# A change to a kernel

A Trainium2 kernel in raw Bass. Each change is traced through the code before it is run; then its result is given, and at the end why.

## The inputs

From the reference program:

~~~python
kernel_name = 'mk_gnn_resnorm_d2_gnn_r64_2f5480'
~~~

The reference program's inputs, by name, type and shape:

~~~text
x: float32 [50000, 128]
src: int32 [12500]
dst: int32 [12500]
edge_attr_128: float32 [12500, 128]
edge_type_8: int32 [12500]
L0_gnn_W_node: float32 [128, 128]
L0_gnn_b_node: float32 [128]
L0_gnn_W_edge: float32 [128, 128]
L0_gnn_b_edge: float32 [128]
L0_gnn_W_msg: float32 [128, 128]
L0_gnn_b_msg: float32 [128]
L1_gnn_W: float32 [2, 8, 128, 128]
L1_gnn_att_q: float32 [2, 128, 1]
L1_gnn_att_k: float32 [2, 128, 1]
L1_gnn_bias: float32 [2, 128]
~~~

## The kernel

This version passes the check below. Parts that the changes do not touch are left out, as marked.

~~~python
from contextlib import ExitStack
import concourse.bass as bass
from concourse import mybir
ALU = mybir.AluOpType
ACT = mybir.ActivationFunctionType
AX = mybir.AxisListType
F32 = mybir.dt.float32
BF16 = mybir.dt.bfloat16
I32 = mybir.dt.int32
U8 = mybir.dt.uint8
P = 128
EPS = 1e-5
SLOPE = 0.2
BIG = 1.0e30
SKIP = 1.0e6
G = 7
class Tally:
    def __init__(self, eng, sem):
        self.eng, self.sem, self.n = eng, sem, 0
    def of(self, ins):
        ins.then_inc(self.sem, 1)
        self.n += 1
        return ins
    def wait(self, n=None):
        self.eng.wait_ge(self.sem, self.n if n is None else n)
    def step(self, ins):
        self.of(ins)
        self.wait()
def graph_layers(nc, x, src, dst, ea, typ, w_node, b_node, w_edge, b_edge, w_msg, b_msg, w_rel, att_q,
                 att_k, bias, out):
    N, D = x.shape
    E = src.shape[0]
    R = w_rel.shape[1]
    TL = -(-E // P)
    NG = TL // G
    EP = P * TL
    QF, LAST = E // P, E % P
    GD = G * D
    HALVES = ((0, 512), (512, GD))
    SL = TL
    SC = SL // 2
    assert SL == 2 * SC
    FULL, REST = E // SL, E % SL
    assert D == P and TL % G == 0 and NG % 2 == 0 and QF == TL - 1 and 0 < LAST < P
    assert FULL == P - 1 and 0 < REST < SL
    BR = 10
    BC = N // P // BR
    BREM = N - BC * BR * P
    assert BREM <= P and (N // P) % BR == 0
    SLOTS = 3
    K_A = 3
    K_H = [K_A + NG, K_A + NG + 1 + 13]
    K_M = [K_H[0] + 1, K_H[1] + 2]
    K_E = [K_H[1], BC + 1]
    END = NG * (R - 1)
    TURN = [0] + [5 * g - 1 - max(0, g - NG + 3) for g in range(1, NG)]
    HA = 8
    N0 = (TURN[HA - 1] + 4, TURN[NG - 1] + 4)
    PIECES = 8
    STORE = [n + 2 * (PIECES - 1) for n in N0]
    SUMS = [STORE[0] + 5 + 4 * g for g in range(HA)]
    for g in range(HA, NG):
        SUMS.append(max(SUMS[-1] + 4, STORE[1] + 5, (g + 1) * (R - 1) + (4 if g < NG - 1 else 2)))
    SPARE = HA - 1
    SPREAD = [max(STORE[g >= HA], (g + 1) * (R - 1)) for g in range(NG - 1)]
    SPREAD.append(max(STORE[1], SUMS[SPARE]) + 1)
    REFILLS = [g for g in range(NG) if g != SPARE] + [SPARE]
    SLOTS_ALL = SUMS[-1] + 10
    CARRIES = ("keys", "turn", "turn", "max", None, "sum", "whole", None)
    W = 2 * BR + 2 * G
    XD, XS = 2 * BR, 2 * BR + G
    assert 0 < K_E[1] - K_M[1] < NG and SUMS[HA] > STORE[1] + 2
    x1_table = nc.dram_tensor("x1_table", (EP, D), F32).ap()
    h1_table = nc.dram_tensor("h1_table", (EP, D), F32).ap()
    typ_rows = nc.dram_tensor("typ_rows", (TL, P), U8).ap()
    same_rows = nc.dram_tensor("same_rows", (TL, P), U8).ap()
    alpha_rows = nc.dram_tensor("alpha_rows", (TL, P), F32).ap()
    with ExitStack() as ctx:
        def sb(name, shape, dt=F32):
            return ctx.enter_context(nc.sbuf_tensor(name, shape, dt))
        def sem(name):
            return ctx.enter_context(nc.semaphore(name))
        xs = sb("xs", [P, TL, D])
        ys = sb("ys", [P, TL, D])
        xd = sb("xd", [P, TL, D])
        work = sb("work", [P, 2, GD])
        stage = sb("stage", [P, SLOTS * BR * D])
        opT = sb("opT", [P, 2, GD])
        typB = sb("typB", [P, 2, GD], U8)
        sameB = sb("sameB", [P, 2, GD], U8)
        wr = sb("wr", [P, R, D])
        q8c = sb("q8c", [P, TL, R])
        q8r = sb("q8r", [TL, R, P])
        mixed = sb("mixed", [P, 2, P])
        identS = sb("identS", [P, P + 2])
        carryF = sb("carryF", [TL, TL])
        carryB = sb("carryB", [TL, TL])
        relu_row = sb("relu_row", [P, 2, P])
        turn = sb("turn", [P, P + 1])
        far = sb("far", [1, TL])
        hotE = sb("hot_edges", [P, TL, R], U8)
        wqk = sb("wqk", [P, 2, 2 * R])
        qk = sb("qk", [P, 2, 2])
        bcol = sb("bcol", [P, 8])
        first = sb("first", [P, 2])
        tail = sb("tail", [P, 1])
        skip = sb("skip", [P, 1])
        keep = sb("keep", [TL, 2])
        epsc = sb("epsc", [P, 1])
        srcI = sb("srcI", [P, TL], I32)
# ... lines 111 to 124 left out
        ps_y = ctx.enter_context(nc.psum_tensor("ps_y", [P, 2, 1024], F32))
        ps_t = ctx.enter_context(nc.psum_tensor("ps_t", [P, 1024], F32))
        ps_k = ctx.enter_context(nc.psum_tensor("ps_k", [P, 512], F32))
        ps_s = ctx.enter_context(nc.psum_tensor("ps_s", [P, 512], F32))
# ... lines 129 to 137 left out
        def scr(n, width=1):
            return xd[:, S0 + n:S0 + n + width, :].rearrange("p a b -> p (a b)")
# ... lines 140 to 153 left out
        def slot(c):
            b = c % SLOTS
            return stage[:, b * BR * D:(b + 1) * BR * D].rearrange("p (r d) -> p r d", d=D)
        def grp(t, g):
            return t[:, g * G:g * G + G, :]
        def cols_of(t, g):
            return grp(t, g).rearrange("p a b -> p (a b)")
        def grpc(t, g):
            return t[:, g * G:g * G + G]
        def masked(n):
            return work[:, n % 3, :] if n % 3 < 2 else opT[:, 0, :]
        def alpha_home(g):
            return cols_of(xs, SPARE if g == NG - 1 else g)
        def back(t):
            return ps_s[:, t * P:(t + 1) * P] if t < 4 else ps_k[:, (t - 4) * P:(t - 3) * P]
        def wide(ap, n):
            return ap.unsqueeze(2).to_broadcast([ap.shape[0], ap.shape[1], n])
        def mid(ap, n):
            return ap.unsqueeze(1).to_broadcast([ap.shape[0], n, ap.shape[1]])
# ... lines 173 to 197 left out
        f_rows = [sem(f"f_rows{j}") for j in range(3)]
        f_q = [sem(f"f_q{j}") for j in range(2)]; f_qs = [sem(f"f_qs{j}") for j in range(2)]
# ... lines 200 to 222 left out
        BLOCKS = ((0, Q16), (Q16, QF))
        WHOLE = ((0, 112), (112, FULL))
        N_IDX = 4 + 3 + 3 + 3 + 3 + 2
        N_PAR = 15
        block = ctx.enter_context(nc.Block())
        @block.sync
        def _(sp):
            def load_rows(dest, v, s):
                for lo, hi in BLOCKS:
                    sp.dma_start(dest[lo:hi, :], v[lo * P:hi * P].rearrange("(t p) -> t p", p=P)).then_inc(s, 16)
                sp.dma_start(dest[QF:TL, 0:LAST], v[QF * P:E].unsqueeze(0)).then_inc(s, 16)
            def src_spread(g):
                if (g + 1) * GD <= E:
                    sp.dma_start(srcB, src_pad[:, g * GD:(g + 1) * GD].to_broadcast([P, GD])).then_inc(srcB_in, 16)
                    return
                real = E - g * GD
                sp.dma_start(srcB[:, 0:real], src_pad[:, g * GD:E].to_broadcast([P, real])).then_inc(srcB_in, 16)
                sp.dma_start(srcB[:, real:GD], src_pad[:, 0:GD - real].to_broadcast([P, GD - real])).then_inc(srcB_in, 16)
            def same_spread(n):
                g = n % NG
                sp.dma_start(sameB[:, n % 2, :], same_flat[:, g * GD:(g + 1) * GD].to_broadcast([P, GD])).then_inc(sameB_in[n % 2], 16)
            def typ_spread(n):
                g = n % NG
                sp.dma_start(typB[:, n % 2, :], typ_flat[:, g * GD:(g + 1) * GD].to_broadcast([P, GD])).then_inc(typB_in[n % 2], 16)
            def edges(c):
                t0_, t1_ = 2 * c * G, min(2 * (c + 1) * G, QF)
                sp.dma_start(ys[:, t0_:t1_, :], ea[t0_ * P:t1_ * P].rearrange("(t p) d -> p t d", p=P)).then_inc(ea_in[c], 16)
                if t1_ == QF:
                    sp.dma_start(ys[0:LAST, QF, :], ea[QF * P:E]).then_inc(ea_in[c], 16)
                    sp.dma_start(ys[LAST:P, QF, :], ea[0:P - LAST]).then_inc(ea_in[c], 16)
            def bulk_step(k):
                b = (k - 1) % SLOTS
                sp.wait_ge(b_norm2, k)
                sp.dma_start(o_bulk[:, (k - 1) * BR:k * BR, :], slot(b)).then_inc(bulk_out[b], 16)
                if k + SLOTS - 1 > BC:
                    return
                sp.wait_ge(bulk_out[b], 16 * ((k - 1) // SLOTS + 1))
                if k + SLOTS - 1 == BC:
                    sp.dma_start(slot(b)[0:BREM, 0, :], x[BC * BR * P:N]).then_inc(bulk_in[b], 16)
                    return
                c = k + SLOTS - 1
                sp.dma_start(slot(b), x_bulk[:, c * BR:(c + 1) * BR, :]).then_inc(bulk_in[b], 16)
# ... lines 265 to 300 left out
            for g in range(NG + 1):
# ... lines 302 to 309 left out
                if g:
                    sp.wait_ge(f_rows[0], g)
                    sp.dma_start(grp(x1_rows, g - 1), grp(xd, g - 1)).then_inc(tab_out[0][(g - 1) % 2], 16)
                    bulk_step(K_A + g - 1)
                if g == NG - 1:
                    sp.wait_ge(p_ready, 1)
                    sp.dma_start(wr[:], w_rel[0].rearrange("r f g -> f r g")).then_inc(w0_in, 16)
            def alpha_store(j, half):
                sp.wait_ge(s_alpha[j], half + 1)
                if half:
                    for g in range(HA):
                        sp.wait_ge(al_in[g], 16 * (j + 1))
                    sp.dma_start(alpha_rows, lg).then_inc(al_out, 16)
                else:
                    sp.dma_start(alpha_rows[0:HA * G, :], lg[0:HA * G, :]).then_inc(al_out, 16)
                sp.wait_ge(al_out, 16 * (2 * j + half + 1))
            def alpha_spread(j, g):
                if g < NG - 1:
                    sp.wait_ge(m_used[j], (g + 1) * (R - 1))
                else:
                    sp.wait_ge(g_mul[j], SPARE + 1)
                sp.dma_start(alpha_home(g), alpha_flat[:, g * GD:(g + 1) * GD].to_broadcast([P, GD])).then_inc(al_in[g], 16)
            def sums_step(j, g):
                sp.wait_ge(g_scan[j], g + 1)
                n = (1 + j) * NG + g + 2
                if n < 3 * NG:
                    same_spread(n)
            def h1_store(g):
                sp.wait_ge(f_rows[1], g + 1)
                sp.dma_start(grp(h1_rows, g), grp(ys, g)).then_inc(tab_out[1][g % 2], 16)
            for j in range(2):
                for k in range(K_H[j], K_M[j] - 1):
# ... lines 342 to 367 left out
        def _(pool):
# ... lines 369 to 379 left out
            nc.gpsimd.affine_select(out=skip[:], in_=skip[:], compare_op=ALU.is_ge, fill=-BIG,
                                    base=HA * G - 1, pattern=[[0, 1]], channel_multiplier=-1).then_inc(skips, 1)
            nc.gpsimd.affine_select(out=identS[:], in_=identS[:], compare_op=ALU.not_equal, fill=1.0, base=1,
                                    pattern=[[-1, P + 2]], channel_multiplier=1).then_inc(consts, 1)
            def gather(g, buf, table, idx, sems, bound=None, first=None):
                u = g % 2
                if g >= 2:
                    pool.wait_ge(sems[u], 16 * G * (g // 2))
                for t in range(g * G, g * G + G):
                    if first is not None:
                        behind(g, first + t - g * G)
                    extra = {} if bound is None else dict(bounds_check=bound, oob_is_err=False)
                    nc.gpsimd.indirect_dma_start(
                        out=buf[:, t, :], out_offset=None, in_=table,
                        in_offset=bass.IndirectOffsetOnAxis(ap=idx[:, t:t + 1], axis=0), **extra).then_inc(sems[u], 16)
            def behind(g, n):
# ... lines 396 to 424 left out
                elif n == 2 * G - 1:
                    pool.wait_ge(f_q[0], i)
            pool.wait_ge(src_r, 1)
            for g in range(NG):
# ... lines 429 to 443 left out
            for j in range(2):
# ... lines 445 to 447 left out
                for g in range(NG):
                    pool.wait_ge((a_norm, refill)[j], g + 1 if j == 0 else REFILLS.index(g) + 1)
                    gather(g, xs, (x1_table, h1_table)[j], posI, xs_in[j + 1], EP - 1)
            for b in range(SLOTS):
                pool.wait_ge(bulk_out[b], 16 * len(range(b, BC + 1, SLOTS)))
            for g in range(NG):
                pool.wait_ge(f_rows[2], g + 1)
                for t in range(g * G, g * G + G):
                    if g == NG - 1:
                        pool.wait_ge(f_rows[2], t - g * G + NG)
                    nc.gpsimd.indirect_dma_start(
                        out=out, out_offset=bass.IndirectOffsetOnAxis(ap=outI[:, t:t + 1], axis=0),
# ... lines 460 to 462 left out
        def _(pe):
# ... lines 464 to 467 left out
            pe.wait_ge(dst_f, 1)
            pe.transpose(ps_t[:, 512:512 + TL], dstF, identQ)
            pe.transpose(ps_t[:, 512 + P:512 + P + TL], outF, identQ).then_inc(dst_T, 1)
            pe.wait_ge(diag_r, 1)
            pe.matmul(ps_k[0:TL, P:P + 2 * TL], ones[0:TL, 0:TL], diags, start=True, stop=True).then_inc(diag_p, 1)
            pe.wait_ge(par_in, 16 * N_PAR)
            pe.transpose(ps_t[:, 0:P], w_sm[:, 0, :], ident).then_inc(wmT_p, 1)
            for a in range(2 * R):
                mm = pe.transpose(ps_y[:, a // R, a % R * P:(a % R + 1) * P], w_all[:, a, :], ident)
            mm.then_inc(wrT_p, 1)
            pe.wait_ge(wmT_s, 1)
            pe.matmul(ps_t[:, P:2 * P], w_sm[:, 1, :], w_mT, start=True, stop=True)
            pe.matmul(ps_t[:, 2 * P:3 * P], w_sm[:, 2, :], w_mT, start=True, stop=True)
            pe.wait_ge(bsum_r, 1)
            pe.matmul(ps_t[:, 3 * P:3 * P + 1], w_mT, bcol[:, 2:3], start=True, stop=True).then_inc(mix_p, 1)
            uses = [0]
            def carry_product(mat, rhs, n):
                uses[0] += 1
                pe.wait_ge(cy_in, uses[0])
                pe.matmul(ps_s[0:TL, 0:n], mat[:], rhs, start=True, stop=True).then_inc(cy_ps, 1)
            def carry_turn():
                uses[0] += 1
                pe.wait_ge(cy_in, uses[0])
                pe.transpose(ps_s[:, 0:P], turn[:, 0:P], ident).then_inc(cy_ps, 1)
# ... lines 492 to 496 left out
            def turn_group(buf, g):
                pe.wait_ge(a_Ts, turned[0])
                for t in range(g * G, g * G + G):
                    mm = pe.transpose(ps_t[:, (t - g * G) * P:(t - g * G + 1) * P], buf[:, t, :], ident)
                mm.then_inc(a_T, 1)
                turned[0] += 1
            def query_scores(j, g, ready, n):
                pe.wait_ge(ready, n)
                if g:
                    pe.wait_ge(f_qs[j], g)
                for t in range(G):
                    mm = pe.matmul(ps_k[:, 3 * P + t * R:3 * P + (t + 1) * R], ys[:, g * G + t, :], wqk[:, 0, j * R:(j + 1) * R],
                                   start=True, stop=True)
                mm.then_inc(f_q[j], 1)
            def positions(g):
                pe.wait_ge(p_step, g + 1)
                for t in range(G):
                    o = ps_y[:, 1, t * P:t * P + SC + 1]
                    for u in range(2):
                        for w in range(2):
                            mm = pe.matmul(o, stepT[:, u, t * P:(t + 1) * P], colbf[:, w, u, :],
                                           start=(u == w == 0), stop=(u == w == 1))
                mm.then_inc(p_row, 1)
            def turn_xs(g):
                pe.wait_ge(xs_in[0][g % 2], (g // 2 + 1) * (16 * G))
                turn_group(xs, g)
            def messages(g):
                if g % 2 == 0:
                    pe.wait_ge(ea_in[g // 2], 16 if g < NG - 2 else 48)
                turn_group(ys, g)
                pe.wait_ge(a_Ts, turned[0])
                if g:
                    pe.wait_ge(a_ys, g)
                for lo, hi in HALVES:
                    pe.matmul(ps_y[:, 0, lo:hi], m_node, opT[:, 0, lo:hi], start=True, stop=False)
                    mm = pe.matmul(ps_y[:, 0, lo:hi], m_edge, opT[:, 1, lo:hi], start=False, stop=True)
                mm.then_inc(a_msg, 1)
            for a in range(2 * R):
                mm = pe.matmul(ps_k[:, 2 * a:2 * a + 2], wT[:, a, :], qk[:, a // R, :], start=True, stop=True)
            mm.then_inc(wqk_p, 1)
            def rows_scores(g):
                pe.wait_ge(f_rows[0], g + 1)
                turn_group(xd, g)
                pe.wait_ge(x_used, min(g + 2, NG))
                query_scores(0, g, a_Ts, turned[0])
            pe.wait_ge(wrT_s, 1)
            pe.wait_ge(c_r, 1)
            turn_xs(0)
            messages(0)
            positions(0)
            pe.wait_ge(prol_d, 1)
            pe.wait_ge(wqk_s, 1)
            for g in range(NG):
                if g < NG - 1:
                    turn_xs(g + 1)
                if g:
                    pe.wait_ge(x_used, g)
                if g >= 2:
                    pe.wait_ge(f_qs[0], g - 1)
                pe.wait_ge(a_scan, g + 1)
                for t in range(G):
                    mm = pe.transpose(back(t), ys[:, g * G + t, :], ident)
                mm.then_inc(x_T, 1)
                if g < NG - 1:
                    messages(g + 1)
                if g:
                    rows_scores(g - 1)
                if g < NG - 1:
                    positions(g + 1)
            uses[0] += 1
            pe.wait_ge(cy_in, uses[0])
            pe.transpose(ps_s[:, 0:TL], rcp[:], identQ).then_inc(cy_ps, 1)
            rows_scores(NG - 1)
            held = [()]
            def ps_t_free(*until):
                for s_, n in held[0]:
                    pe.wait_ge(s_, n)
                held[0] = until
            def layer(j):
                def turn_rows(g):
                    pe.wait_ge(xs_in[j + 1][g % 2], (g // 2 + 1) * (16 * G))
                    ps_t_free((m_Ts[j], g + 1))
                    for t in range(G):
                        mm = pe.transpose(ps_t[:, t * P:(t + 1) * P], xs[:, g * G + t, :], ident)
                    mm.then_inc(m_T[j], 1)
                def back_rows(g):
                    pe.wait_ge(g_act[j], g + 1)
                    if j == 0:
                        ps_t_free((f_rows[1], g + 1), (f_qs[1], g + 1))
                    else:
                        ps_t_free((last_used, g + 1))
                    for t in range(G):
                        mm = pe.transpose(ps_t[:, t * P:(t + 1) * P], ys[:, g * G + t, :], ident)
                    if j == 0:
                        for t in range(G):
                            mm = pe.matmul(ps_t[:, GD + t * R:GD + (t + 1) * R], ys[:, g * G + t, :], wqk[:, 0, R:2 * R],
                                           start=True, stop=True)
                    mm.then_inc(g_T[j], 1)
                def carry(p):
                    kind = CARRIES[p]
                    if kind == "keys":
                        uses[0] += 1
                        pe.wait_ge(cy_in, uses[0])
                        pe.transpose(ps_s[0:TL, 0:P], kcol, ident).then_inc(cy_ps, 1)
                    elif kind == "turn":
                        carry_turn()
                    elif kind == "max":
                        carry_product(carryB, mx[:, 0:1], 1)
                    elif kind == "sum":
                        carry_product(carryF, fm[:, P - 1:P], 1)
                    elif kind == "whole":
                        carry_product(carryB, rcp[:, 0:1], 1)
                def key_scores(g):
                    pe.wait_ge(m_Ts[j], g + 1)
                    if g:
                        pe.wait_ge(k_c[j], g)
                    for t in range(G):
                        mm = pe.matmul(ps_k[:, t * R:(t + 1) * R], xs[:, g * G + t, :], wqk[:, 1, j * R:(j + 1) * R],
                                       start=True, stop=True)
                    mm.then_inc(k_s[j], 1)
                def product(g, r, n):
                    u = g % 2
                    if r:
                        pe.wait_ge(m_mask[j], n + 1)
                    for lo, hi in HALVES:
                        rows = masked(n)[:, lo:hi] if r else cols_of(xs, g)[:, lo:hi]
                        mm = pe.matmul(ps_y[:, u, lo:hi], wr[:, r, :], rows, start=(r == 0), stop=(r == R - 1))
                    if r:
                        mm.then_inc(m_used[j], 1)
                pe.wait_ge(f_qs[j], NG)
                for r in range(R):
                    mm = pe.transpose(ps_y[0:TL, 1, r * P:(r + 1) * P], q8c[:, :, r], ident)
                mm.then_inc(q_T, 1)
                turn_rows(0)
                pe.wait_ge(w_diff, j + 1)
                for n in range(SLOTS_ALL):
                    g, r = n // (R - 1), n % (R - 1) + 1
                    if n < END:
                        if r == 1:
                            if g == 1:
                                pe.wait_ge(q_used, j + 1)
                                carry_product(carryB, q8r[:, :, 0], R)
                            pe.wait_ge(m_Ts[j], g + 1)
                            if g >= 2:
# ... lines 641 to 643 left out
                    for s in range(NG):
                        if TURN[s] + 2 == n:
                            key_scores(s)
                        if s and TURN[s] == n:
                            turn_rows(s)
                        if SUMS[s] + 2 == n:
                            back_rows(s)
                    for half in range(2):
                        if n in range(N0[half], STORE[half], 2):
                            carry((n - N0[half]) // 2)
                    if n == STORE[1] + 1:
                        uses[0] += 1
                        pe.wait_ge(cy_in, uses[0])
                        pe.matmul(ps_s[:, 0:1], ident[0:TL, HA * G - 1:HA * G].to_broadcast([TL, P]), keep[:, 1:2],
                                  start=True, stop=True).then_inc(cy_ps, 1)
            for j in range(2):
                layer(j)
        @block.scalar
        def _(act):
            a = nc.scalar
            def copy(o, i_):
                return a.activation(o, i_, ACT.Copy)
            def out_of_psum(o, i_, producer, n, done):
                act.wait_ge(producer, n)
                copy(o, i_).then_inc(done, 1)
            act.dma_start(w_sm[:, 0, :], w_msg).then_inc(par_in, 16)
            act.dma_start(w_sm[:, 1, :], w_node).then_inc(par_in, 16)
# ... lines 671 to 680 left out
            act.wait_ge(wmT_p, 1)
            copy(w_mT, ps_t[:, 0:P]).then_inc(wmT_s, 1)
            act.wait_ge(wrT_p, 1)
            copy(wT[:, 0:R, :], ps_y[:, 0, :].rearrange("p (a b) -> p a b", b=P))
            copy(wT[:, R:2 * R, :], ps_y[:, 1, :].rearrange("p (a b) -> p a b", b=P)).then_inc(wrT_s, 1)
            act.wait_ge(mix_p, 1)
            copy(m_node, ps_t[:, P:2 * P]).then_inc(mix_s, 1)
            copy(m_edge, ps_t[:, 2 * P:3 * P]).then_inc(mix_s, 1)
            def root(k, lo, hi):
                h = k % 2
                return a.activation(sd[:, h, lo:hi], df[:, h, lo:hi], ACT.Sqrt, bias=epsc[:, 0:1], scale=1.0 / D)
            def bulk_norm(k, half, rows=range(BR)):
                h, c, done = k % 2, k - half, (b_norm1, b_norm2)[half]
                for r in rows:
                    n = half * BR + r
                    ins = a.activation(slot(c)[:, r, :], slot(c)[:, r, :], ACT.Identity,
                                       bias=nm[:, h, n:n + 1], scale=rs[:, h, n:n + 1])
                if rows[-1] == BR - 1:
                    ins.then_inc(done, 1)
            def bulk_step(k, first=True, second=True):
                act.wait_ge(b_sum, k + 1)
                root(k, 0 if first else BR, 2 * BR if second else BR).then_inc(b_sd, 1)
                act.wait_ge(b_rs, k + 1)
                if first:
                    bulk_norm(k, 0)
                if second:
                    bulk_norm(k, 1)
            def norm_rows(buf, g, h, o, done, each=False):
                for t in range(G):
                    ins = a.activation(buf[:, g * G + t, :], buf[:, g * G + t, :], ACT.Identity,
                                       bias=nm[:, h, o + t:o + t + 1], scale=rs[:, h, o + t:o + t + 1])
                    if each or t == G - 1:
                        ins.then_inc(done, 1)
            def query_scores_out(j, g):
                out_of_psum(grp(q8c, g), ps_k[:, 3 * P:3 * P + G * R].rearrange("p (t r) -> p t r", r=R), f_q[j], g + 1, f_qs[j])
            turned = [0]
            def turned_out(o):
                turned[0] += 1
                out_of_psum(o, ps_t[:, 0:GD], a_T, turned[0], a_Ts)
            def messages_out(g):
                act.wait_ge(a_msg, g + 1)
                a.activation(cols_of(ys, g), ps_y[:, 0, 0:GD], ACT.Identity, bias=bcol[:, 4:5]).then_inc(a_ys, 1)
            act.wait_ge(wqk_p, 1)
            copy(wqk[:], ps_k[:, 0:4 * R].rearrange("p (a c) -> p c a", c=2)).then_inc(wqk_s, 1)
            act.wait_ge(c_r, 1)
            turned_out(opT[:, 0, :])
# ... lines 727 to 734 left out
            for g in range(NG + 1):
# ... lines 736 to 738 left out
                    act.wait_ge(b_rs, k + 1)
                if g == NG:
                    norm_rows(xd, g - 1, h, XD, f_rows[0])
                if g:
                    bulk_norm(k, 0, range(BR // 2))
                if g > 1:
                    query_scores_out(0, g - 2)
                if g < NG - 1:
                    act.wait_ge(a_msg, g + 1)
                    turned_out(opT[:, 0, :])
                if g:
                    bulk_norm(k, 0, range(BR // 2, BR))
                if g < NG - 1:
                    turned_out(opT[:, 1, :])
                if 0 < g < NG:
                    norm_rows(xd, g - 1, h, XD, f_rows[0])
                if g:
                    bulk_norm(k, 1, range(BR // 2))
                if g < NG - 1:
                    messages_out(g + 1)
                if g:
                    turned_out(cols_of(ys, g - 1))
                    bulk_norm(k, 1, range(BR // 2, BR))
                    norm_rows(xs, g - 1, h, XS, a_norm)
                if g < NG:
                    act.wait_ge(b_sum, k + 2)
                    root(k + 1, 0, W).then_inc(b_sd, 1)
            query_scores_out(0, NG - 1)
            for j in range(2):
                def rows_T(g):
                    out_of_psum(cols_of(xs, g), ps_t[:, 0:GD], m_T[j], g + 1, m_Ts[j])
                def keys_out(g):
                    out_of_psum(grp(k8c, g), ps_k[:, 0:G * R].rearrange("p (t r) -> p t r", r=R), k_s[j], g + 1, k_c[j])
                def products_out(g):
                    out_of_psum(cols_of(ys, g), ps_y[:, g % 2, 0:GD], m_used[j], (g + 1) * (R - 1), m_ys[j])
                for k in range(K_H[j], K_M[j] - 1):
                    bulk_step(k)
                def relu_sums(g):
                    act.wait_ge(g_scan[j], g + 1)
                    a.activation(cols_of(ys, g), cols_of(ys, g), ACT.Relu, bias=bcol[:, 5 + j:6 + j]).then_inc(g_act[j], 1)
                def fill(g):
                    copy(grp(xs, g), mid(relu_row[:, 0, :], G)).then_inc(refill, 1)
                def h1_out(g):
                    act.wait_ge(g_T[0], g + 1)
                    copy(cols_of(ys, g), ps_t[:, 0:GD]).then_inc(f_rows[1], 1)
                    copy(grp(q8c, g), ps_t[:, GD:GD + G * R].rearrange("p (t r) -> p t r", r=R)).then_inc(f_qs[1], 1)
                def last_norm(g):
                    act.wait_ge(f_sum, g + 1)
                    root(g, XD, XD + G).then_inc(f_sd, 1)
                    act.wait_ge(f_rs, g + 1)
                    norm_rows(xd, g, g % 2, XD, f_rows[2], each=g == NG - 1)
                k = K_M[j] - 1
                act.wait_ge(b_sum, k + 1)
                root(k, 0, 2 * BR).then_inc(b_sd, 1)
                rows_T(0)
                act.wait_ge(b_rs, k + 1)
                bulk_norm(k, 0, range(BR // 2))
                for n in range(SLOTS_ALL):
                    g, r = n // (R - 1), n % (R - 1) + 1
                    k = K_M[j] + g
                    if n == 0:
                        bulk_norm(k - 1, 0, range(BR // 2, BR))
                    if k <= K_E[j] and r in (2, 3):
                        bulk_norm(k - 1, 1, range((r - 2) * BR // 2, (r - 1) * BR // 2))
                    if k < K_E[j] and r == 4:
                        act.wait_ge(b_sum, k + 1)
                        root(k, 0, 2 * BR).then_inc(b_sd, 1)
                    if k < K_E[j] and r in (6, 7):
                        if r == 6:
                            act.wait_ge(b_rs, k + 1)
                        bulk_norm(k, 0, range((r - 6) * BR // 2, (r - 5) * BR // 2))
                    for s in range(NG):
                        if TURN[s] + 2 == n:
                            keys_out(s)
                        if s and TURN[s] == n:
                            rows_T(s)
                        if SUMS[s] == n:
                            relu_sums(s)
                        if j == 0 and SUMS[s] + 3 == n:
                            h1_out(s)
                            if s not in (SPARE, NG - 1):
                                fill(s)
                        if j == 1 and SUMS[s] + 6 == n:
                            last_norm(s)
                    for half in range(2):
                        if n == N0[half] + 8:
                            act.wait_ge(s_arg[j], half + 1)
                            ins = a.activation(lg, lg, ACT.Exp)
                            if half:
                                ins = a.activation(keep[:, 0:1], keep[:, 0:1], ACT.Exp)
                            ins.then_inc(s_exp[j], 1)
                    if j == 1 and r == R - 1 and k == K_E[j]:
                        bulk_step(BC + 1, first=False)
                    if n < END and r == R - 1:
                        products_out(g)
                if j == 0:
                    fill(NG - 1)
                    act.wait_ge(g_mul[0], NG)
                    fill(SPARE)
        @block.vector
        def _(dve):
            v = nc.vector
            T = Tally(dve, pro)
            STT, TT, TS = v.scalar_tensor_tensor, v.tensor_tensor, v.tensor_scalar
            scan = v.tensor_tensor_scan
            dve.wait_ge(src_in, 64)
            T.step(v.tensor_copy(srcF, srcR))
            dve.sem_inc(src_f, 1)
            dve.wait_ge(idx_in, 16 * N_IDX)
            T.of(v.tensor_copy(dstF, dstR))
            T.of(TT(same[:], dstR, prevR, ALU.is_equal))
            T.of(TT(nxt[:], dstR, nextR, ALU.is_equal))
            T.of(v.tensor_copy(first[:], dstS[:, 0:SL:SC]))
            T.of(TT(diffS[:, 0:SC], dstS[:, 0:SC], aboveS[:, SC:SL], ALU.subtract))
            T.of(TT(diffS[:, SC:SL], dstS[:, SC:SL], dstS[:, 0:SC], ALU.subtract))
            T.step(v.tensor_copy(typ8, typR))
            T.of(v.tensor_copy(same8, same[:]))
            T.step(STT(outF, nxt[:], SKIP, dstF, ALU.mult, ALU.add))
            dve.sem_inc(flags_f, 1)
            dve.sem_inc(dst_f, 1)
            dve.wait_ge(src_T, 1)
            T.of(v.tensor_copy(srcI[:], ps_s[:, 0:TL]))
            T.step(TS(src1[:], ps_s[:, 0:TL], 1.0, None, ALU.add))
            dve.sem_inc(src_r, 1)
            T.of(scan(pre[:], same[:], same[:], 1.0, ALU.mult, ALU.min))
            T.of(scan(suf[:, ::-1], nxt[:, ::-1], nxt[:, ::-1], 1.0, ALU.mult, ALU.min))
            dve.wait_ge(dst_T, 1)
            T.of(TS(dstG[:], ps_t[:, 512:512 + TL], float(N - 1), None, ALU.min))
            T.step(v.tensor_copy(outI[:], ps_t[:, 512 + P:512 + P + TL]))
            dve.sem_inc(dst_r, 1)
            T.of(TS(lowS, diffS, 255, None, ALU.bitwise_and))
# ... lines 870 to 878 left out
            def spread_steps(g):
                dve.wait_ge(srcB_in, 16 * (g + 1 if g < NG - 1 else g + 2))
                T.of(TS(stepT[:, 0, :], srcB, first[:, 0:1], None, ALU.is_ge))
                T.wait()
                TS(stepT[:, 1, :], srcB, first[:, 1:2], None, ALU.is_ge).then_inc(p_step, 1)
# ... lines 884 to 888 left out
            T.of(v.memset(spread[:, 2 * TL + 1:2 * TL + 2], 0.0))
            T.of(v.tensor_copy(spread[:, 1:2 * TL + 1], ps_k[0:TL, P:P + 2 * TL]))
            T.step(TS(far[0:1, :], ps_k[0:1, P:P + TL], 1.0, BIG, ALU.subtract, ALU.mult))
            T.of(scan(carryF[:], spread[:, 0:TL], identS[0:TL, 0:TL], 0.0, ALU.mult, ALU.add))
            T.step(scan(carryB[:, ::-1], spread[:, TL + 2:2 * TL + 2][:, ::-1], identS[0:TL, 2:TL + 2][:, ::-1],
                        0.0, ALU.mult, ALU.add))
            uses = [0]
            def hand_over():
                uses[0] += 1
                dve.sem_inc(cy_in, 1)
            def take():
                dve.wait_ge(cy_ps, uses[0])
            def carried():
                hand_over()
                take()
            dve.wait_ge(par_in, 16 * N_PAR)
            T.of(TT(bcol[:, 2:3], bcol[:, 0:1], bcol[:, 1:2], ALU.add))
            T.step(TS(relu_row[:], relu_row[:], 0.0, None, ALU.max))
            dve.sem_inc(bsum_r, 1)
            carried()
# ... lines 909 to 911 left out
            dve.wait_ge(mix_s, 2)
            T.step(TT(bcol[:, 4:5], ps_t[:, 3 * P:3 * P + 1], bcol[:, 3:4], ALU.add))
            dve.sem_inc(c_r, 1)
            dve.wait_ge(deg_T, 1)
# ... lines 916 to 918 left out
            def sums(k, lo, hi):
                stats, s2, d = (a[:, k % 2, lo:hi] for a in (st, sm, df))
                T.wait()
                T.of(TT(s2, stats[:, :, 1:3], stats[:, :, 4:6], ALU.add))
                T.step(TT(d, stats[:, :, 1], stats[:, :, 4], ALU.subtract))
                T.step(STT(d, d, 32.0, d, ALU.mult, ALU.mult))
                return TT(d, d, s2[:, :, 1], ALU.add)
            def scales(k, lo, hi):
                dev, s2, r_, n_ = (a[:, k % 2, lo:hi] for a in (sd, sm, rs, nm))
                T.step(v.reciprocal(r_, dev))
                return STT(n_, s2[:, :, 0], -0.5, r_, ALU.mult, ALU.mult)
            def bulk_first(k, rows=range(BR)):
                dve.wait_ge(bulk_in[k % SLOTS], 16 * (k // SLOTS + 1))
                for r in rows:
                    T.of(v.bn_stats(st[:, k % 2, r, :], slot(k)[:, r, :]))
            def bulk_shift(k):
                dve.wait_ge(b_norm1, k)
                T.of(TT(slot(k - 1), slot(k - 1), mid(relu_row[:, 1, :], BR), ALU.add))
            def bulk_second(k, rows=range(BR)):
                for r in rows:
                    if r == 0:
                        T.wait()
                    T.of(v.bn_stats(st[:, k % 2, BR + r, :], slot(k - 1)[:, r, :]))
            def bulk_sums(k, lo=0, hi=2 * BR):
                sums(k, lo, hi).then_inc(b_sum, 1)
            def bulk_scales(k, lo=0, hi=2 * BR):
                dve.wait_ge(b_sd, k + 1)
                scales(k, lo, hi).then_inc(b_rs, 1)
            def bulk_step(k, first=True, second=True):
                if first:
                    bulk_first(k)
                if second:
                    bulk_shift(k)
                    bulk_second(k)
                bulk_sums(k, 0 if first else BR, 2 * BR if second else BR)
                bulk_scales(k, 0 if first else BR, 2 * BR if second else BR)
            def bulk_piece(n, k):
                if 0 < n < 3:
                    bulk_first(k, range((n - 1) * BR // 2, n * BR // 2))
                elif n == 3:
                    bulk_shift(k)
                elif n == 4:
                    bulk_second(k)
                    bulk_sums(k)
                elif n == 6:
                    bulk_scales(k)
            def row_stats(buf, g, h, o):
                for t in range(G):
                    T.of(v.bn_stats(st[:, h, o + t, :], buf[:, g * G + t, :]))
# ... lines 968 to 981 left out
            def running_sums(g, n, done):
                dve.wait_ge(sameB_in[n % 2], 16 * (n // 2 + 1))
                ins = scan(cols_of(ys, g), sameB[:, n % 2, :], cols_of(ys, g), tail[:, 0:1] if g else 0.0, ALU.mult, ALU.add)
                if g < NG - 1:
                    T.step(ins)
                    ins = v.tensor_copy(tail[:], ys[:, g * G + G - 1, P - 1:P])
                ins.then_inc(done, 1)
# ... lines 989 to 1024 left out
            for j in range(2):
# ... lines 1026 to 1039 left out
                def own_queries():
                    take()
                    for r in range(R):
                        T.of(STT(q8r[:, r, :], suf[:], ps_s[0:TL, r:r + 1], q8r[:, r, :], ALU.mult, ALU.add))
                    T.wait()
                    T.step(TT(q8r[:], q8r[:], hot[:], ALU.mult))
                    T.step(v.tensor_reduce(qR[:], q8r[:].rearrange("p r e -> p e r"), AX.X, ALU.add))
                def chain(p, half):
                    if p == 0:
                        lo, hi = (HA, NG) if half else (0, HA)
                        own = slice(lo * G, hi * G)
                        if not half:
                            T.of(v.memset(kcol[:, HA * G:TL], 0.0))
                        dve.wait_ge(k_c[j], hi)
                        T.step(TT(k8c[:, own, :], k8c[:, own, :], hotE[:, own, :], ALU.mult))
                        T.step(v.tensor_reduce(kcol[:, own], k8c[:, own, :], AX.X, ALU.add))
                        hand_over()
                    elif p == 1:
                        take()
                        if half:
                            dve.wait_ge(al_out, 16 * (2 * j + 1))
                        T.step(TT(keyed[:], qR[:], ps_s[0:TL, 0:P], ALU.add))
                        T.step(STT(lg, keyed[:], SLOPE, keyed[:], ALU.mult, ALU.max))
                        if not half:
                            dve.wait_ge(skips, 1)
                            T.step(TS(lg, lg, skip[0:TL, 0:1], None, ALU.add))
                        T.step(scan(fm, gate[:], lg, -BIG, ALU.add, ALU.max))
                        T.step(v.tensor_copy(turn[0:TL, 0:1], fm[:, P - 1:P]))
                        hand_over()
                    elif p == 2:
                        take()
                        T.of(scan(turn[0:1, 1:TL + 1], far[0:1, :], ps_s[0:1, 0:TL], -BIG, ALU.add, ALU.max))
                        T.step(v.memset(turn[0:1, 0:1], -BIG))
                        hand_over()
                    elif p == 3:
                        take()
                        T.step(v.tensor_copy(mx[:, 0:1], ps_s[0:TL, 0:1]))
                        T.step(scan(fm, gate[:], lg, mx[:, 0:1], ALU.add, ALU.max))
                        T.step(TT(t0[:], nxt[:], fm, ALU.mult))
                        T.step(TT(t0[:], fm, t0[:], ALU.subtract))
                        T.step(scan(mx[:, ::-1], nxt[:, ::-1], t0[:, ::-1], 0.0, ALU.mult, ALU.add))
                        hand_over()
                    elif p == 4:
                        take()
                        T.step(STT(mx, suf[:], ps_s[0:TL, 0:1], mx, ALU.mult, ALU.add))
                        if half:
                            T.of(TT(keep[:, 0:1], keep[:, 0:1], mx[:, P - 1:P], ALU.subtract))
                        else:
                            T.of(v.tensor_copy(keep[:, 0:1], mx[:, P - 1:P]))
                        T.step(TT(lg, lg, mx, ALU.subtract))
                        dve.sem_inc(s_arg[j], 1)
                    elif p == 5:
                        dve.wait_ge(s_exp[j], half + 1)
                        T.step(scan(fm, same[:], lg, 0.0, ALU.mult, ALU.add))
                        hand_over()
                    elif p == 6:
                        take()
                        T.step(STT(fm, pre[:], ps_s[0:TL, 0:1], fm, ALU.mult, ALU.add))
# ... lines 1098 to 1100 left out
                        hand_over()
                    elif p == 7:
                        take()
                        T.step(STT(rcp[:], suf[:], ps_s[0:TL, 0:1], rcp[:], ALU.mult, ALU.add))
# ... lines 1105 to 1110 left out
                def own_part():
                    T.step(TT(keep[:, 1:2], keep[:, 1:2], rcp[:, P - 1:P], ALU.mult))
                    T.step(TT(keep[:, 1:2], keep[:, 1:2], keep[:, 0:1], ALU.mult))
                    hand_over()
                def weighted(g):
                    if g == HA:
                        take()
                        T.step(TT(tail[:], tail[:], ps_s[:, 0:1], ALU.mult))
                    dve.wait_ge(m_ys[j], g + 1)
                    dve.wait_ge(al_in[g], 16 * (j + 1))
                    TT(cols_of(ys, g), alpha_home(g), cols_of(ys, g), ALU.mult).then_inc(g_mul[j], 1)
                    dve.wait_ge(g_mul[j], g + 1)
                    running_sums(g, (1 + j) * NG + g, g_scan[j])
                def last_rows(g):
                    dve.wait_ge(g_T[1], g + 1)
                    T.step(TT(cols_of(xd, g), ps_t[:, 0:GD], cols_of(xd, g), ALU.add))
                    dve.sem_inc(last_used, 1)
                    row_stats(xd, g, g % 2, XD)
                    sums(g, XD, XD + G).then_inc(f_sum, 1)
                def last_scales(g):
                    dve.wait_ge(f_sd, g + 1)
                    scales(g, XD, XD + G).then_inc(f_rs, 1)
                for n in range(SLOTS_ALL):
                    g, r = n // (R - 1), n % (R - 1) + 1
                    if n < END:
                        k = K_M[j] + g
                        m = j * NG + g
                        piece = bulk_piece if k < K_E[j] else lambda n, k: None
                        if r == 1:
                            dve.wait_ge(m_Ts[j], g + 1)
                            dve.wait_ge(typB_in[m % 2], 16 * (m // 2 + 1))
                            piece(0, k)
                        if n >= 3:
                            dve.wait_ge(m_used[j], n - 2)
                        STT(masked(n), typB[:, m % 2, :], float(r), cols_of(xs, g),
                            ALU.is_equal, ALU.mult).then_inc(m_mask[j], 1)
                        piece(r, k)
                    for half in range(2):
                        if n in range(N0[half], STORE[half] + 1, 2):
                            chain((n - N0[half]) // 2, half)
                    if n == STORE[1] + 1:
                        own_part()
                    for s in range(NG):
                        if SUMS[s] == n:
                            weighted(s)
                        if j == 1 and SUMS[s] + 6 == n:
                            last_rows(s)
                        if j == 1 and SUMS[s] + 7 == n:
                            last_scales(s)
                    if n == 3 * (R - 1) - 1:
                        own_queries()
                    if j == 1 and n < END and r == R - 1 and K_M[j] + g == K_E[j]:
                        bulk_step(BC + 1, first=False)
_INS = ['x', 'src', 'dst', 'edge_attr_128', 'edge_type_8', 'L0_gnn_W_node', 'L0_gnn_b_node', 'L0_gnn_W_edge',
        'L0_gnn_b_edge', 'L0_gnn_W_msg', 'L0_gnn_b_msg', 'L1_gnn_W', 'L1_gnn_att_q', 'L1_gnn_att_k', 'L1_gnn_bias']
def kernel(**inputs):
    import numpy as np
    import concourse.bacc as bacc
    from concourse.bass_utils import run_bass_kernel_spmd
    nc = bacc.Bacc("TRN2", target_bir_lowering=False, num_devices=1)
    arrays, args = {}, []
    for name in _INS:
        a = np.ascontiguousarray(inputs[name])
        arrays[f"in_{name}"] = a
        args.append(nc.dram_tensor(f"in_{name}", a.shape, mybir.dt.from_np(a.dtype), kind="ExternalInput").ap())
    args.append(nc.dram_tensor("out_0", inputs["x"].shape, F32, kind="ExternalOutput").ap())
    graph_layers(nc, *args)
    r = run_bass_kernel_spmd(nc, [arrays], core_ids=[0])
    return r.results[0]["out_0"]
~~~

## The check

Each version is built for the chip and then run in the instruction-level simulator with its race detector on. The run must end, and the outputs must be finite and agree with the reference within bounds. A version can fail by a data race, a semaphore race, a deadlock, NaN or inf, wrong values, a read of memory that it has not written, or a refusal by the build. The simulator fills memory that was never written with NaN and refuses most reads of bytes that still belong to an earlier tile.

## Change 1, to the kernel above

~~~diff
--- before.py
+++ after.py
@@ -53,15 +53,16 @@
     K_M = [K_H[0] + 1, K_H[1] + 2]
     K_E = [K_H[1], BC + 1]
     END = NG * (R - 1)
-    TURN = [0] + [5 * g - 1 - max(0, g - NG + 3) for g in range(1, NG)]
+    TURN = [0] + [5 * g - 1 - (0, 1, 3)[max(0, g - NG + 3)] for g in range(1, NG)]
     HA = 8
     N0 = (TURN[HA - 1] + 4, TURN[NG - 1] + 4)
     PIECES = 8
     STORE = [n + 2 * (PIECES - 1) for n in N0]
-    SUMS = [STORE[0] + 5 + 4 * g for g in range(HA)]
+    SUMS = [STORE[0] + 5 + 3 * g for g in range(HA)]
     for g in range(HA, NG):
-        SUMS.append(max(SUMS[-1] + 4, STORE[1] + 5, (g + 1) * (R - 1) + (4 if g < NG - 1 else 2)))
+        SUMS.append(max(SUMS[-1] + 3, STORE[1] + 5, (g + 1) * (R - 1) + (5 if g < NG - 1 else 2)))
     SPARE = HA - 1
+    QK = [SUMS[g] > TURN[-1] + 2 for g in range(NG)].index(True)
     SPREAD = [max(STORE[g >= HA], (g + 1) * (R - 1)) for g in range(NG - 1)]
     SPREAD.append(max(STORE[1], SUMS[SPARE]) + 1)
     REFILLS = [g for g in range(NG) if g != SPARE] + [SPARE]
@@ -581,13 +582,22 @@
                     mm.then_inc(m_T[j], 1)
                 def back_rows(g):
                     pe.wait_ge(g_act[j], g + 1)
-                    if j == 0:
+                    if j == 0 and g >= QK:
+                        pe.wait_ge(k_c[0], NG)
+                        pe.wait_ge(f_qs[1], g)
+                        for t in range(G):
+                            mm = pe.matmul(ps_k[:, t * R:(t + 1) * R], ys[:, g * G + t, :], wqk[:, 0, R:2 * R],
+                                           start=True, stop=True)
+                        mm.then_inc(f_q[1], 1)
+                    if j == 0 and g < QK:
                         ps_t_free((f_rows[1], g + 1), (f_qs[1], g + 1))
+                    elif j == 0:
+                        ps_t_free((f_rows[1], g + 1))
                     else:
                         ps_t_free((last_used, g + 1))
                     for t in range(G):
                         mm = pe.transpose(ps_t[:, t * P:(t + 1) * P], ys[:, g * G + t, :], ident)
-                    if j == 0:
+                    if j == 0 and g < QK:
                         for t in range(G):
                             mm = pe.matmul(ps_t[:, GD + t * R:GD + (t + 1) * R], ys[:, g * G + t, :], wqk[:, 0, R:2 * R],
                                            start=True, stop=True)
@@ -781,7 +791,10 @@
                 def h1_out(g):
                     act.wait_ge(g_T[0], g + 1)
                     copy(cols_of(ys, g), ps_t[:, 0:GD]).then_inc(f_rows[1], 1)
-                    copy(grp(q8c, g), ps_t[:, GD:GD + G * R].rearrange("p (t r) -> p t r", r=R)).then_inc(f_qs[1], 1)
+                    if g < QK:
+                        copy(grp(q8c, g), ps_t[:, GD:GD + G * R].rearrange("p (t r) -> p t r", r=R)).then_inc(f_qs[1], 1)
+                def queries_out(g):
+                    out_of_psum(grp(q8c, g), ps_k[:, 0:G * R].rearrange("p (t r) -> p t r", r=R), f_q[1], g - QK + 1, f_qs[1])
                 def last_norm(g):
                     act.wait_ge(f_sum, g + 1)
                     root(g, XD, XD + G).then_inc(f_sd, 1)
@@ -814,11 +827,13 @@
                             rows_T(s)
                         if SUMS[s] == n:
                             relu_sums(s)
+                        if j == 0 and SUMS[s] + 4 == n and s >= QK:
+                            queries_out(s)
                         if j == 0 and SUMS[s] + 3 == n:
                             h1_out(s)
                             if s not in (SPARE, NG - 1):
                                 fill(s)
-                        if j == 1 and SUMS[s] + 6 == n:
+                        if j == 1 and SUMS[s] + 5 == n:
                             last_norm(s)
                     for half in range(2):
                         if n == N0[half] + 8:
@@ -1153,9 +1168,9 @@
                     for s in range(NG):
                         if SUMS[s] == n:
                             weighted(s)
+                        if j == 1 and SUMS[s] + 5 == n:
+                            last_rows(s)
                         if j == 1 and SUMS[s] + 6 == n:
-                            last_rows(s)
-                        if j == 1 and SUMS[s] + 7 == n:
                             last_scales(s)
                     if n == 3 * (R - 1) - 1:
                         own_queries()
~~~

### Trace

1. The hunks in order.
- TURN: the last two entries come earlier; N0[1] and STORE[1] follow.
- SUMS: spacing 3 instead of 4; offset 5 for groups below NG-1.
- QK: first group whose SUMS exceeds TURN[-1] + 2.
- `back_rows`: for j == 0, g >= QK the query matmuls go to `ps_k[:, 0:G*R]`, wait on `k_c[0]` and `f_qs[1]`, and increment `f_q[1]`; `ps_t_free` holds only `f_rows[1]`.
- `h1_out`: the q8c copy stays for g < QK; new `queries_out` reads ps_k, waits on `f_q[1]`, increments `f_qs[1]`.
- Scalar loop: `queries_out` at SUMS+4; `last_norm` at SUMS+5.
- Vector loop: `last_rows` at SUMS+5, `last_scales` at SUMS+6.

2. Numbers. `ps_y[:, a // R, a % R * P:...]` and the copy of a 1024-wide row into R blocks give R = 8. NG follows from the print: E = 12500 gives TL = 98 and `NG = TL // G` = 14, even and above HA = 8. `0 < K_E[1] - K_M[1] < NG` and the SBUF size (three [P, TL, D] fp32 tiles, 3584·NG bytes each per partition; `stage` 15360, `work` and `opT` 14336) allow 14. Slots are worked for NG = 14, with 12 and 10 checked where it matters.
- NG = 14: TURN = 0, 4, 9, ..., 54 (g = 11), 58, 61. N0 = (38, 65), STORE = (52, 79), END = 98.
- SUMS[0..7] = 57, 60, 63, 66, 69, 72, 75, 78. SUMS[8..13] = 84, 87, 90, 93, 96, 100. SLOTS_ALL = 110.
- QK: first SUMS above 63 is 66, so QK = 3. The assert 84 > 81 holds.
- NG = 12: TURN[-2:] = 48, 51; STORE[1] = 69; QK = 0; SUMS[8..11] = 81, 84, 87, 90.
- NG = 10: TURN[7..9] = 34, 38, 41; the index is 0 at g = 7, 1 at g = 8, 2 at g = 9, all inside the tuple; QK = 0.

3. Can the new ps_k write collide with key scores? `key_scores` uses the same bank. The last one runs at PE slot TURN[-1]+2 = 63, and `keys_out(13)` at scalar slot 63. `back_rows(3)` at slot 68 waits on `k_c[0] >= NG`, which fires after the last `keys_out` read. The region is 56 fp32 columns, inside one bank, and each matmul has start and stop. Successive groups wait on `f_qs[1] >= g`, the copy of group g-1. In layer 1, `key_scores(0)` comes after `pe.wait_ge(f_qs[j], NG)`, which covers the last `queries_out`. The printed vector reads of ps_k are in the prologue. Closed.

4. Semaphore counts. `f_qs[1]` gets one increment per group, all from the scalar engine: `h1_out(0..2)` at 60, 63, 66, then `queries_out(3..13)` at 70, 73, ..., 104, all below 110. The total is NG and the order is ascending. `f_q[1]` is incremented once per g >= QK, and the wait value g-QK+1 runs 1..11. `query_scores` is called only with j = 0 in the printed lines, so `f_q[1]` has one source.

5. Does the `ys` overwrite race the new matmuls? They read `ys[:, g*G+t, :]` after `g_act`. `h1_out` writes ys after `g_T[0] >= g+1`, which is incremented by the last transpose, issued after those matmuls. The Trainium skill, TensorE: Matmul & The Clock Gate, states that matmuls complete in program order, so the reads are finished.

6. q8c writes by `queries_out(g)`: the earlier reader is the transposes at the head of `layer(0)`, which precede the `f_q[1]` increment on PE in program order. The next reader follows the `f_qs[1] >= NG` wait. With ps_t no longer read for queries, `f_rows[1]` alone frees it for g >= QK.

7. Deadlock in layer 0 from `pe.wait_ge(f_qs[1], g)`? SUMS[g-1]+4 equals SUMS[g]+1 at spacing 3; PE waits at slot SUMS[g]+2. For g = 4: PE at 71 needs `queries_out(3)` at scalar slot 70. Everything ahead of it on the scalar queue must depend on earlier PE slots only: `relu_sums(4)` at 69, `h1_out(3)` at 69 (PE slot 68), `products_out(9)` at 69 (products to slot 69). Slot 70 holds no other group item. `relu_sums(4)` needs `weighted(4)` at vector slot 69, which needs `m_ys >= 5` and `al_in[4]`, long since issued. No cycle forms.

8. ps_t sharing with the new TURN. PE: `turn_rows(12)` at 58, `back_rows(0)` at 59, `turn_rows(13)` at 61, `back_rows(1)` at 62. `back_rows(0)` needs `rows_T(12)` at scalar 58; `turn_rows(13)` needs `h1_out(0)` at 60; `back_rows(1)` needs `rows_T(13)` at 61 and `relu_sums(1)` at 60. For j = 0 all are met.

9. The same sequence for j = 1. `back_rows(0)` at PE slot 59 sets held to `(last_used, 1)`. `turn_rows(13)` at PE slot 61 waits for it. `last_used` is incremented in `last_rows(0)` at vector slot SUMS[0]+5 = 62. Does the vector engine reach the end of slot 62 while PE is stopped in slot 61? At slot n it waits `m_used >= n-2`: at 62 that is 60, products 0..59. PE issues the slot-61 product before the s loop, so 62 increments are reachable. The g = 8 inputs `m_Ts >= 9` are old. `weighted(1)` at 60 is free. `last_rows(0)` needs `g_T[1] >= 1`, from slot 59. It proceeds; the old code had 62 against 63 with the same margin of one.

10. `back_rows(g+1)` for j = 1, g from 1, waits on `last_used >= g+1`, from vector slot SUMS[g]+5: the same slot at spacing 3, an earlier one for g = 7 and g = 12. The vector side needs `m_used >= n-2` and `g_T[1] >= g+1`, both earlier on PE. At slot 62, `chain` half 1 has not begun. From 65, chain pieces sit at odd slots, ahead of `last_rows`. Slot 65: `chain(0,1)` waits on `k_c >= 14`, scalar slot 63. Ahead of it on scalar: `last_norm(0)` at 62 needs `f_sum` (vector 62) and `f_rs` (vector 63), and `relu_sums(2)` at 63 needs `weighted(2)`; vector 63 needs `m_used >= 61`. `key_scores(13)` at PE 63 follows `back_rows(1)`, released at vector 62. Slot 71: `chain(3,1)` takes the carry of piece 2, issued at PE 69. Slot 77: piece 6 takes the carry from PE 75. Each `take` in a chain piece needs a slot n-2 carry. Slot 75: `s_exp` comes at scalar 73, after `last_norm(3)` at 71, which needs vector 72.

11. The scalar engine blocked in `last_norm(s)` until vector slot SUMS[s]+6: what does that slot need from scalar? Slot 69, `last_norm(2)` at 68: `weighted(4)` needs `m_ys >= 5`, old. Late groups: `weighted(12)` at 96 needs `products_out(11..12)` at 83 and 90; `weighted(13)` at 100 needs slot 97, ahead of `last_norm(11)` at 98. Within a vector slot s ascends, so `last_scales(s)` precedes `weighted(s+2)`. Bulk pieces: K_M[1] = 33 and bulk work lasts under NG groups; at r = 6 `bulk_scales` needs the root from r = 4. A block at scalar slot m needs vector m+1, which needs roots only from m-1. The scalar wait on `b_sum` at r = 4 is same-slot. The `bulk_step(BC + 1)` slot depends on BC; in it scalar runs `last_norm` first, while vector runs `bulk_step` at slot end waiting on `b_sd`. A cycle needs SUMS[s]+5 = 7g+6 with g = BC+1-33. For NG = 14, SUMS+5 = 62, 65, ..., 83; 62 means g = 8 and 83 means g = 11. BC = 50000 // 128 // 10 = 39, so g = 7 and the slot is 55, which is none of these. The old offsets (63, 67, ..., 83 at s = 5) also contained 83 and passed.

12. Statistics buffers `st`, `df`, `rs` alternate by g % 2 in columns XD; group g+2 starts six slots later, after `last_used` and `g_T` chains through `relu_sums(g+2)`, which follows `last_norm(g)` on scalar. The sync loop that uses SUMS and SPREAD is left out, as are parts of `layer` and `chain`.

13. Weighing. The printed lines show no certain fault. The riskiest new access is the query matmul into ps_k, closed by `pe.wait_ge(k_c[0], NG)` and `pe.wait_ge(f_qs[1], g)`. The open item is the left-out sync loop of step 12. The forecast is a pass.

Verdict before the run: it passes the check (chance of passing: 66 in 100).

### Result

The version passed the check.

## Why change 1 passed

A near version failed with a data race:

~~~text
RaceCondition: Single-core race (core 0)
WRITE(ys) without proper synchronization with prior op READ(ys) which is PE instruction #1402, but this WRITE is only synchronized with PE instructions through #1401.
Prior Instruction I-4027 :  PE Matmult wait:S[f_qs1]>=3 out=[dt.float32@ps_k_set:[[512, 128], [1, 8]]] in=[dt.float32@wqk_set+8:[[32, 128], [1, 8]], dt.float32@ys_set+2688:[[12544, 128], [1, 128]]] start_tensor_calc=True stop_tensor_calc=True tile_size=(128, 128) tile_position=(0, 0) 
[cut]
~~~

From that version to this one:

~~~diff
--- before.py
+++ after.py
@@ -583,4 +583,11 @@
                 def back_rows(g):
                     pe.wait_ge(g_act[j], g + 1)
+                    if j == 0 and g >= QK:
+                        pe.wait_ge(k_c[0], NG)
+                        pe.wait_ge(f_qs[1], g)
+                        for t in range(G):
+                            mm = pe.matmul(ps_k[:, t * R:(t + 1) * R], ys[:, g * G + t, :], wqk[:, 0, R:2 * R],
+                                           start=True, stop=True)
+                        mm.then_inc(f_q[1], 1)
                     if j == 0 and g < QK:
                         ps_t_free((f_rows[1], g + 1), (f_qs[1], g + 1))
@@ -596,11 +603,4 @@
                                            start=True, stop=True)
                     mm.then_inc(g_T[j], 1)
-                    if j == 0 and g >= QK:
-                        pe.wait_ge(k_c[0], NG)
-                        pe.wait_ge(f_qs[1], g)
-                        for t in range(G):
-                            mm = pe.matmul(ps_k[:, t * R:(t + 1) * R], ys[:, g * G + t, :], wqk[:, 0, R:2 * R],
-                                           start=True, stop=True)
-                        mm.then_inc(f_q[1], 1)
                 def carry(p):
                     kind = CARRIES[p]
~~~

The easiest break was the new query matmuls in `back_rows`. They read `ys[:, g * G + t, :]`, and `h1_out` overwrites `cols_of(ys, g)` after only `act.wait_ge(g_T[0], g + 1)`. The rule is that a wait on the increment of a matmul or transpose covers PE work up to that instruction, not later work. The message states this ("only synchronized with PE instructions through #1401"). The Trainium skill, TensorE: Matmul & The Clock Gate, states that matmuls complete in program order.

Here the query block is issued before the transposes, so `mm.then_inc(g_T[j], 1)` on the last transpose covers its reads. In the original, the matmuls into `ps_t[:, GD + t * R:...]` stood before that increment and carried it.

The near version put the block after the increment. I-4027 is the next PE instruction, #1402. It writes `ps_k`, waits `f_qs1>=3` and reads `ys_set+2688` = 3·7·128, so g = QK = 3, t = 0. `wqk_set+8` is `R:2 * R`. The racing write is cut from the message; the copy in `h1_out(3)` is the write to that group which waits on `g_T[0]`, and the PE instruction before #1402 is the transpose that carries that increment. On a chip that copy could replace rows before PE reads them (not run). The waits on `k_c[0]` and `f_qs[1]` protect only `ps_k`.

The trace in hindsight. Step 5 decided it: the `g_T[0]` increment follows the query matmuls. The stride 12544 = 98·128 confirms NG = 14, and `f_qs1>=3` confirms QK = 3.

Step 1 is false in "the last two entries come earlier": the entry for g = NG-2 loses 1 in both versions and stays 58; only the last moves, from 62 to 61. Step 11 is right about the old offsets: STORE[0] = 52, so old SUMS[0] = 57 and SUMS+6 gives 63 and 83. It is incomplete in that the new list "62, 65, ..., 83" omits 89, 92, 95, 98, 101, 105; none equals 7g+6 below END. Step 12 rested on the left-out sync loop. The simulator run ended, which settles the deadlock doubt there.

To carry over. When matmuls that read an SBUF buffer are moved and given their own semaphore, and that buffer's next writer relies on a direct wait for a matmul's or transpose's increment, check that this increment is on the last of them or on a matmul or transpose issued after them.
